# A change to a kernel

A Trainium2 kernel in raw Bass. Each change is traced through the code before it is run; then its result is given, and at the end why.

## The inputs

From the reference program:

~~~python
kernel_name = 'mk_conv_preact_d1_conv_nhwc768_9e1717'
_drawn_inputs = setup_inputs
def setup_inputs(seed: int = 0):
    np.random.seed(seed)
    _w = jnp.asarray
    def _rec_inputs():
        import jax
        import jax.numpy as jnp
        _gk = jax.random.key(seed)
        x = -0.0001538 + 1 * jax.random.normal(jax.random.fold_in(_gk, 1), (8, 32, 32, 768), jnp.float32)
        return x
    x = _rec_inputs()
    def _L0_conv_setup():
        import jax, jax.numpy as jnp
        import numpy as np
        B, Hs, Ws, DIM = (8, 32, 32, 768)
        NH, HD = (12, 64)
        def get_rel_pos(size, rel_pos):
            coords = jnp.arange(size)[:, None] - jnp.arange(size)[None, :] + (size - 1)
            return rel_pos[coords]
        key = jax.random.key(seed)
        ks = jax.random.split(key, 7)
        inv = 1.0 / np.sqrt(DIM)
        return {'x': jax.random.normal(ks[0], (B, Hs, Ws, DIM), jnp.float32), 'qkv_w': jax.random.normal(ks[1], (3 * DIM, DIM), jnp.float32) * inv, 'qkv_b': jax.random.normal(ks[2], (3 * DIM,), jnp.float32) * 0.02, 'proj_w': jax.random.normal(ks[3], (DIM, DIM), jnp.float32) * inv, 'proj_b': jax.random.normal(ks[4], (DIM,), jnp.float32) * 0.02, 'rel_pos_h': jax.random.normal(ks[5], (2 * Hs - 1, HD), jnp.float32) * 0.02, 'rel_pos_w': jax.random.normal(ks[6], (2 * Ws - 1, HD), jnp.float32) * 0.02}
    _L0_conv_all = _L0_conv_setup()
    _L0_conv_in = {k: v for k, v in _L0_conv_all.items() if k in ('qkv_w', 'qkv_b', 'proj_w', 'proj_b', 'rel_pos_h', 'rel_pos_w', )}
    del _L0_conv_all
    return {
        "x": x,
        "L0_conv_qkv_w": _L0_conv_in["qkv_w"],
        "L0_conv_qkv_b": _L0_conv_in["qkv_b"],
        "L0_conv_proj_w": _L0_conv_in["proj_w"],
        "L0_conv_proj_b": _L0_conv_in["proj_b"],
        "L0_conv_rel_pos_h": _L0_conv_in["rel_pos_h"],
        "L0_conv_rel_pos_w": _L0_conv_in["rel_pos_w"],
    }
def setup_inputs(seed=0):
    import zlib
    import numpy as np
    out = dict(_drawn_inputs(seed))
    spreads = {}
    factors = {'L0_conv_qkv_b': 2.739,
     'L0_conv_proj_b': 2.841,
     'L0_conv_rel_pos_h': 3.294,
     'L0_conv_rel_pos_w': 2.838}
    for name, (base, spread) in spreads.items():
        noise = np.random.default_rng([zlib.crc32(name.encode()), seed]).standard_normal(out[name].shape)
        drawn = base * np.exp(spread * noise) if base else spread * noise
        out[name] = jnp.asarray(drawn.astype(out[name].dtype))
    for name, factor in factors.items():
        out[name] = (out[name] * factor).astype(out[name].dtype)
    return out
~~~

## The kernel

This version passes the check below. Parts that the changes do not touch are left out, as marked.

~~~python
from contextlib import ExitStack
import numpy as np
import concourse.bass as bass
from concourse import mybir
F32 = mybir.dt.float32
F32R = mybir.dt.float32r
ACT = mybir.ActivationFunctionType
ALU = mybir.AluOpType
AX_X = mybir.AxisListType.X
P = 128
B, HS, WS, C = 8, 32, 32, 768
T = HS * WS
HALF = T // 2
NH, D = 12, 64
NPAIR = NH // 2
NIT = B * NPAIR
CB = C // P
KB = T // P
NREL = 2 * HS - 1
GROUP = C // 32
PER_GROUP = GROUP // CB
EPS = 1e-5
SCALE = float(D) ** -0.5
def positive(value):
    return not isinstance(value, int) or value > 0
def words(ap):
    return ap.bitcast(F32)
def project_qkv(nc, x_t, w_t, bias_cols, group_mean, qk_hi, qk_lo, v_rows):
    QK = 2 * CB
    VN = C // 2
    VG = 2 * (HALF // P)
    NG = QK + VG
    BANKS, SLOTS = 5, 4
    with ExitStack() as ctx:
        sb = lambda name, shape, dt: ctx.enter_context(nc.sbuf_tensor(name, shape, dt))
        sem = lambda name: ctx.enter_context(nc.semaphore(name))
# ... lines 37 to 54 left out
        ps = ctx.enter_context(nc.psum_tensor("ps_qkv", [P, BANKS, HALF], F32))
        ps_stat = ctx.enter_context(nc.psum_tensor("ps_stat", [P, HALF], F32))
# ... lines 57 to 119 left out
            def deviation(i):
                act.wait_ge(var_ready, i + 1)
                nc.scalar.activation(std[:, :], gvar[:, :], ACT.Sqrt).then_inc(std_ready, 1)
            def split_hi(n, h):
                act.wait_ge(x_normed, n + 1)
                nc.scalar.activation(x_hi[:, h], x_raw[:, :, h * HALF:(h + 1) * HALF], ACT.Identity).then_inc(x_hi_done, 1)
# ... lines 126 to 153 left out
        def _(dve):
# ... lines 155 to 164 left out
            STEPS = 2 * CB + 6
# ... lines 166 to 189 left out
            def normalise(n, h, i):
                dve.wait_ge(dve_step, 1 + (i + 1) * STEPS)
                if positive((n - 1) * NG):
                    dve.wait_ge(group_done, (n - 1) * NG)
                xh = x_raw[:, :, h * HALF:(h + 1) * HALF]
                nc.vector.tensor_scalar(xh, xh, gmean[:, 0:1], rstd[:, 1:2], ALU.subtract, ALU.mult).then_inc(x_normed, 1)
                dve.wait_ge(x_hi_done, n + 1)
                nc.vector.tensor_tensor(x_lo[:, h], xh, words(x_hi[:, h]), ALU.subtract).then_inc(x_lo_done, 1)
            def image(i, last):
                normalise(2 * i + 1, 1, i)
                for h in range(2):
# ... lines 201 to 203 left out
                    for g in range(QK):
# ... lines 205 to 210 left out
                        nc.vector.scalar_tensor_tensor(out_lo[:, s, :], ps[:, g % BANKS, :], bias[:, g:g + 1],
                                                       words(out_hi[:, s, :]), ALU.add, ALU.subtract).then_inc(lo_out, 1)
                    if h == 0 and not last:
                        reciprocal_deviation(i + 1)
# ... lines 215 to 223 left out
        def _(pe):
            def group_average(done, ready, col, i):
                pe.wait_ge(ready, i + 1)
                nc.tensor.matmul(ps_stat[:, 0:2], mean4[:, :], col, start=True, stop=True).then_inc(done, 1)
            def image(i, last):
                for h in range(2):
                    n = 2 * i + h
                    pe.wait_ge(x_lo_done, n + 1)
                    for g in range(NG):
                        if BANKS <= g < BANKS + QK:
                            pe.wait_ge(lo_out, n * QK + g - BANKS + 1)
                        else:
                            before = g - BANKS - QK if g >= BANKS else g - BANKS
                            pe.wait_ge(v_out, VG + n * VG + before + 1)
                        if g < QK:
                            out = ps[:, g % BANKS, :]
# ... lines 240 to 267 left out
def attend(nc, qk_hi, qk_lo, v_pairs, rel_tables, one_hots, identity, rel_scratch, den_scratch, rec_scratch, o_pairs):
    q_hi_d, k_hi_d = qk_hi
    q_lo_d, k_lo_d = qk_lo
    SLOTS = 4
    with ExitStack() as ctx:
        sb = lambda name, shape, dt: ctx.enter_context(nc.sbuf_tensor(name, shape, dt))
        pb = lambda name, shape: ctx.enter_context(nc.psum_tensor(name, shape, F32))
        sem = lambda name: ctx.enter_context(nc.semaphore(name))
        two = lambda name, shape, dt: [sb(f"{name}{i}", shape, dt) for i in range(2)]
        q_hi = two("q_hi", [P, 2, T], F32R)
        q_lo = two("q_lo", [P, 2, T], F32R)
        q_max = two("q_max", [P, 2, T], F32R)
        k_hi = two("k_hi", [P, 2, T], F32R)
        k_lo = two("k_lo", [P, 2, T], F32R)
        v = two("v", [P, KB, P], F32)
        qp_hi = sb("qp_hi", [P, T], F32R)
# ... lines 284 to 287 left out
        rel = sb("rel", [P, T], F32)
        prob = sb("prob", [P, 2, SLOTS, T], F32)
# ... lines 290 to 301 left out
        ps_s = pb("ps_s", [P, 2, T])
        ps_o = pb("ps_o", [P, T])
        aux = pb("aux", [P, T])
        own = [slice(0, D), slice(D, P)]
        h_rows = [slice(D, D + HS), slice(0, HS)]
        w_rows = [slice(D + HS, P), slice(HS, D)]
        max_row = [slice(D, D + 1), slice(0, 1)]
        consts_in, consts_out, memsets, table_lo = sem("consts_in"), sem("consts_out"), sem("memsets"), sem("table_lo")
        qp_in, heads_in, offs_stored, rel_in, max_rows_in, o_stored = (
            sem(n) for n in ("qp_in", "heads_in", "offs_stored", "rel_in", "max_rows_in", "o_stored"))
        den_stored, den_in, rec_stored, rec_in = (sem(n) for n in ("den_stored", "den_in", "rec_stored", "rec_in"))
        offs_done, offs_out = sem("offs_done"), sem("offs_out")
        q_copied, rel_hi_done, rel_lo_done = sem("q_copied"), sem("rel_hi_done"), sem("rel_lo_done")
        tile_done, max_done, max_ready, max_t_ps, max_t_done = (
            sem(n) for n in ("tile_done", "max_done", "max_ready", "max_t_ps", "max_t_done"))
        s_done, exp_done, pv_done = sem("s_done"), sem("exp_done"), sem("pv_done")
        sums = [sem("sum0"), sem("sum1")]
        den_done, den_out, rec_small, raw_out, o_done = (
            sem(n) for n in ("den_done", "den_out", "rec_small", "raw_out", "o_done"))
        block = ctx.enter_context(nc.Block())
        SCORES = 2 * KB
        TILES = 2 * 2 * KB
        PER_STEP = (0, 0, 5, 5, 5, 5, 6, 6)
        FIRST_TILE = [sum(PER_STEP[:kb]) for kb in range(KB)]
        MEMSETS = 7
        CONSTS_OUT = 9
        def pairs(engine, pair):
            for n in range(3):
                pair(n, n % 2)
            with engine.Fori(1, NIT // 2 - 2) as j:
                pair(2 * j + 1, 1)
                pair(2 * j + 2, 0)
            for n in range(NIT - 3, NIT):
                pair(n, n % 2)
        def before(n, end):
            return not isinstance(n, int) or n < end
        @block.sync
        def _(sp):
            sp.wait_ge(memsets, 1)
            for a, table in enumerate(rel_tables):
                for e in range(2):
                    sp.dma_start(offs[own[e], 0, a * P + e * D:a * P + e * D + NREL], table).then_inc(consts_in, 16)
            for e in range(2):
                sp.dma_start(rel[own[e], :], one_hots).then_inc(consts_in, 16)
            sp.dma_start(ident[:, :], identity).then_inc(consts_in, 16)
            def load_qp(n):
                sp.dma_start(words(qp_hi[:, :]), q_hi_d[n]).then_inc(qp_in, 16)
                sp.dma_start(words(qp_lo[:, :]), q_lo_d[n]).then_inc(qp_in, 16)
            def load_heads(n, s):
                for dst, src in ((q_hi, q_hi_d), (k_hi, k_hi_d), (q_lo, q_lo_d), (k_lo, k_lo_d)):
                    for e in range(2):
                        sp.dma_start(words(dst[s][own[e], e, :]), src[n][own[e], :]).then_inc(heads_in, 16)
                sp.dma_start(v[s][:, :, :], v_pairs[n]).then_inc(heads_in, 16)
            def store_offs(n, s):
                sp.wait_ge(offs_out, 4 * (n + 1))
                for a in range(2):
                    sp.dma_start(rel_scratch[s, a], offs[:, a, :]).then_inc(offs_stored, 16)
            def load_rel(n, s):
                sp.wait_ge(offs_stored, 32 * (n + 1))
                for a, rows in enumerate((h_rows, w_rows)):
                    for e in range(2):
                        src = bass.AP(rel_scratch.tensor, ((2 * s + a) * P + e * D) * T, [[T, HS], [T + WS, HS], [1, WS]])
                        sp.dma_start(rel[rows[e], :].rearrange("p (a b) -> p a b", b=WS), src).then_inc(rel_in, 16)
            def load_max_rows(n, s):
                sp.wait_ge(max_t_done, n + 1)
                for e in range(2):
                    dst = words(q_max[s][max_row[e], e, :]).rearrange("p (a b) -> p a b", b=P)
                    sp.dma_start(dst, words(mx_t[e * KB:(e + 1) * KB, :])).then_inc(max_rows_in, 16)
            def reshape_denominators(n):
                sp.wait_ge(den_out, n + 1)
                sp.dma_start(den_scratch, den[0:P:D, :]).then_inc(den_stored, 16)
                sp.wait_ge(den_stored, 16 * (n + 1))
                sp.dma_start(den_cols[:, :], den_scratch.rearrange("e (p j) -> (e p) j", j=2 * T // P)).then_inc(den_in, 16)
                sp.wait_ge(rec_small, n + 1)
                sp.dma_start(rec_scratch.rearrange("e (p j) -> (e p) j", j=2 * T // P), rec_cols[:, :]).then_inc(rec_stored, 16)
                if positive(n):
                    sp.wait_ge(o_done, n)
                sp.wait_ge(rec_stored, 16 * (n + 1))
                for e in range(2):
                    src = bass.AP(rec_scratch.tensor, e * T, [[0, D], [1, T]])
                    sp.dma_start(rec[own[e], :], src).then_inc(rec_in, 16)
            def store_o(n):
                sp.wait_ge(o_done, n + 1)
                sp.dma_start(o_pairs[n], o[:, :]).then_inc(o_stored, 16)
            load_qp(0)
            sp.wait_ge(memsets, MEMSETS)
            load_heads(0, 0)
            store_offs(0, 0)
            load_qp(1)
            sp.wait_ge(consts_out, CONSTS_OUT)
            load_rel(0, 0)
            store_offs(1, 1)
            load_qp(2)
            sp.wait_ge(rel_lo_done, 4)
            load_rel(1, 1)
            load_max_rows(0, 0)
            def pair(n, s):
                if before(n, NIT - 2):
                    store_offs(n + 2, s)
                if before(n, NIT - 1):
                    if positive(KB * n):
                        sp.wait_ge(pv_done, KB * n)
                    load_heads(n + 1, 1 - s)
                if before(n, NIT - 2):
                    sp.wait_ge(rel_lo_done, 4 * (n + 2))
                if before(n, NIT - 3):
                    load_qp(n + 3)
                if before(n, NIT - 2):
                    load_rel(n + 2, s)
                if positive(n):
                    reshape_denominators(n - 1)
                    store_o(n - 1)
                if before(n, NIT - 1):
                    load_max_rows(n + 1, 1 - s)
            pairs(sp, pair)
            reshape_denominators(NIT - 1)
            store_o(NIT - 1)
            sp.wait_ge(o_stored, 16 * NIT)
        @block.gpsimd
        def _(pool):
            nc.gpsimd.memset(offs[:, 0, 0:2 * P], 0.0).then_inc(memsets, 1)
            nc.gpsimd.memset(ones[:, :], 1.0).then_inc(memsets, 1)
            for s in range(2):
                nc.gpsimd.memset(words(k_lo[s][:, :, :]), 0.0).then_inc(memsets, 1)
                nc.gpsimd.memset(words(q_max[s][:, :, :]), 0.0).then_inc(memsets, 1)
            nc.gpsimd.memset(mx[:, :], 0.0).then_inc(memsets, 1)
            def pair(n, s):
                for kb in range(1, KB):
                    pool.wait_ge(exp_done, SCORES * n + 2 * kb + 1)
                    if kb == 1:
                        if positive(n):
                            pool.wait_ge(den_done, n)
                        nc.gpsimd.tensor_tensor(prob_sum[:, 0, :], prob[:, 0, 0, :], prob[:, 0, 1, :], ALU.add).then_inc(sums[0], 1)
                    else:
                        pool.wait_ge(sums[0], (KB - 1) * n + kb - 1)
                        nc.gpsimd.tensor_tensor(prob_sum[:, 0, :], prob_sum[:, 0, :], prob[:, 0, kb % SLOTS, :],
                                                ALU.add).then_inc(sums[0], 1)
            pairs(pool, pair)
        @block.scalar
        def _(act):
            act.wait_ge(consts_in, 16 * 7)
            nc.scalar.activation(rel_hi[:, :, :], offs[:, 0, 0:2 * P], ACT.Identity).then_inc(consts_out, 1)
            for s in range(2):
                for e in range(2):
                    nc.scalar.activation(k_hi[s][own[1 - e], e, :], rel[own[1 - e], :], ACT.Identity).then_inc(consts_out, 1)
            act.wait_ge(memsets, MEMSETS)
            for s in range(2):
                for e in range(2):
                    nc.scalar.activation(k_lo[s][max_row[e], e, :], rel[max_row[e], :], ACT.Identity,
                                         scale=0.0, bias=1.0).then_inc(consts_out, 1)
            act.wait_ge(table_lo, 1)
            def copy_offs(n):
                for c in range(4):
                    act.wait_ge(offs_done, 4 * n + c + 1)
                    if c == 0 and positive(n):
                        act.wait_ge(offs_stored, 32 * n)
                    nc.scalar.activation(offs[:, c // 2, (c % 2) * HALF:(c % 2 + 1) * HALF],
                                         aux[:, (c % 2) * HALF:(c % 2 + 1) * HALF], ACT.Identity).then_inc(offs_out, 1)
            def rel_high(n, s, e):
                if e == 0:
                    act.wait_ge(rel_in, 64 * (n + 1))
                nc.scalar.activation(q_hi[s][h_rows[e], e, :], rel[h_rows[e], :], ACT.Identity).then_inc(rel_hi_done, 1)
                nc.scalar.activation(q_hi[s][w_rows[e], e, :].rearrange("p (h w) -> p h w", w=WS),
                                     rel[w_rows[e], :].rearrange("p (w h) -> p h w", h=HS), ACT.Identity).then_inc(rel_hi_done, 1)
            def copy_q(n, s):
                act.wait_ge(heads_in, 16 * 9 * (n + 1))
                for e in range(2):
                    nc.scalar.activation(q_max[s][own[e], e, :], words(q_hi[s][own[e], e, :]), ACT.Identity).then_inc(q_copied, 1)
            def copy_output(n):
                act.wait_ge(pv_done, KB * (n + 1))
                if positive(n):
                    act.wait_ge(o_done, n)
                nc.scalar.activation(raw[:, :], ps_o[:, :], ACT.Identity).then_inc(raw_out, 1)
            def copy_denominators(n):
                act.wait_ge(den_done, n + 1)
                if positive(n):
                    act.wait_ge(den_stored, 16 * n)
                nc.scalar.activation(den[:, :], aux[:, :], ACT.Identity).then_inc(den_out, 1)
            copy_offs(0)
            copy_offs(1)
            rel_high(0, 0, 0)
            rel_high(0, 0, 1)
            copy_q(0, 0)
            def pair(n, s):
                if before(n, NIT - 2):
                    copy_offs(n + 2)
                for kb in range(KB):
                    for e in range(2):
                        act.wait_ge(s_done, SCORES * n + 2 * kb + e + 1)
                        if positive(KB * n + kb - SLOTS + 1):
                            act.wait_ge(pv_done, KB * n + kb - SLOTS + 1)
                            summed = max(kb - SLOTS, 1) if kb >= SLOTS else kb - SLOTS + 1
                            act.wait_ge(sums[e], (KB - 1) * n + summed)
                        nc.scalar.activation(prob[:, e, kb % SLOTS, :], ps_s[:, e, :], ACT.Exp).then_inc(exp_done, 1)
                    if kb < 2 and before(n, NIT - 1):
                        rel_high(n + 1, 1 - s, kb)
                    if kb == 0 and positive(n):
                        copy_output(n - 1)
                    if kb == 1 and positive(n):
                        copy_denominators(n - 1)
                    if kb == 2 and before(n, NIT - 1):
                        copy_q(n + 1, 1 - s)
            pairs(act, pair)
            copy_output(NIT - 1)
            copy_denominators(NIT - 1)
        @block.vector
        def _(dve):
            dve.wait_ge(consts_out, 1)
            nc.vector.tensor_tensor(rel_lo[:, :, :].rearrange("p a b -> p (a b)"), offs[:, 0, 0:2 * P],
                                    words(rel_hi[:, :, :]).rearrange("p a b -> p (a b)"), ALU.subtract).then_inc(table_lo, 1)
            dve.wait_ge(memsets, MEMSETS)
            def rel_low(n, s, e):
                dve.wait_ge(rel_hi_done, 4 * n + 2 * e + 2)
                nc.vector.tensor_tensor(q_lo[s][h_rows[e], e, :], rel[h_rows[e], :], words(q_hi[s][h_rows[e], e, :]),
                                        ALU.subtract).then_inc(rel_lo_done, 1)
                q_lo_w, q_hi_w = (x[s][w_rows[e], e, :].rearrange("p (h w) -> p h w", w=WS) for x in (q_lo, q_hi))
                nc.vector.tensor_tensor(q_lo_w, rel[w_rows[e], :].rearrange("p (w h) -> p h w", h=HS), words(q_hi_w),
                                        ALU.subtract).then_inc(rel_lo_done, 1)
            def row_max(n, t):
                dve.wait_ge(tile_done, TILES * n + t + 1)
                if t == 0 and positive(n):
                    dve.wait_ge(max_ready, n)
                nc.vector.reduce_max(half_max[:, t:t + 1], aux[:, (t % 2) * HALF:(t % 2 + 1) * HALF], AX_X).then_inc(max_done, 1)
            def negate_max(n):
                dve.wait_ge(max_done, TILES * (n + 1))
                if positive(n):
                    dve.wait_ge(max_t_ps, n)
                nc.vector.reduce_max(mx[:, 0:2 * KB], half_max[:, :].rearrange("p (t h) -> p t h", h=2), AX_X).then_inc(max_ready, 1)
                dve.wait_ge(max_t_ps, n + 1)
                if positive(n):
                    dve.wait_ge(max_rows_in, 32 * n)
                nc.vector.tensor_scalar(mx_t[:, :], aux[0:2 * KB, 0:P], -1.0, None, ALU.mult).then_inc(max_t_done, 1)
            def add(n, kb):
                dve.wait_ge(exp_done, SCORES * n + 2 * kb + 2)
                if kb == 1:
                    if positive(n):
                        dve.wait_ge(den_done, n)
                    nc.vector.tensor_tensor(prob_sum[:, 1, :], prob[:, 1, 0, :], prob[:, 1, 1, :], ALU.add).then_inc(sums[1], 1)
                else:
                    dve.wait_ge(sums[1], (KB - 1) * n + kb - 1)
                    nc.vector.tensor_tensor(prob_sum[:, 1, :], prob_sum[:, 1, :], prob[:, 1, kb % SLOTS, :],
                                            ALU.add).then_inc(sums[1], 1)
            def invert_denominators(n):
                dve.wait_ge(den_in, 16 * (n + 1))
                if positive(n):
                    dve.wait_ge(rec_stored, 16 * n)
                nc.vector.reciprocal(rec_cols[:, :], den_cols[:, :]).then_inc(rec_small, 1)
            def normalise(n):
                dve.wait_ge(rec_in, 32 * (n + 1))
                dve.wait_ge(raw_out, n + 1)
                if positive(n):
                    dve.wait_ge(o_stored, 16 * n)
                nc.vector.tensor_tensor(o[:, :], raw[:, :], rec[:, :], ALU.mult).then_inc(o_done, 1)
            rel_low(0, 0, 0)
            rel_low(0, 0, 1)
            for t in range(TILES):
                row_max(0, t)
            negate_max(0)
            def pair(n, s):
                for kb in range(KB):
                    if kb >= 2:
                        add(n, kb - 1)
                    elif kb == 0 and positive(n):
                        add(n - 1, KB - 1)
                    if kb < 2 and before(n, NIT - 1):
                        rel_low(n + 1, 1 - s, kb)
                    if before(n, NIT - 1):
                        for t in range(FIRST_TILE[kb], FIRST_TILE[kb] + PER_STEP[kb]):
                            row_max(n + 1, t)
                    if kb == 3 and positive(n):
                        invert_denominators(n - 1)
                    if kb == 6 and positive(n):
                        normalise(n - 1)
                if before(n, NIT - 1):
                    negate_max(n + 1)
# ... lines 577 to 579 left out
            normalise(NIT - 1)
        @block.tensor
        def _(pe):
            def offsets(n):
                pe.wait_ge(qp_in, 32 * (n + 1))
                for c in range(4):
                    a, half = c // 2, c % 2
                    if c < 2:
                        if positive(n - 1):
                            pe.wait_ge(max_t_done, n - 1)
                        elif isinstance(n, int) and n == 1:
                            pe.wait_ge(offs_out, 4)
                    else:
                        pe.wait_ge(offs_out, 4 * n + c - 1)
                    for j, (table, q) in enumerate(((rel_hi, qp_hi), (rel_hi, qp_lo), (rel_lo, qp_hi))):
                        if a == 0:
                            moving = q[:, half * HALF:(half + 1) * HALF]
                        else:
                            moving = q[:, :].rearrange("p (h w) -> p w h", w=WS)[:, half * WS // 2:(half + 1) * WS // 2, :]
                        mm = nc.tensor.matmul(aux[:, half * HALF:(half + 1) * HALF], table[:, a, :], moving,
                                              start=(j == 0), stop=(j == 2))
                    mm.then_inc(offs_done, 1)
            def max_tile(n, s, t):
                e, qb, half = t // (2 * KB), t // 2 % KB, t % 2
                if t == 0:
                    if before(n, NIT - 1):
                        pe.wait_ge(offs_out, 4 * (n + 2))
                    if positive(n - 1):
                        pe.wait_ge(den_out, n - 1)
                    pe.wait_ge(heads_in, 16 * 9 * (n + 1))
                if t >= 2:
                    pe.wait_ge(max_done, TILES * n + t - 1)
                if t % (2 * KB) == 0:
                    pe.wait_ge(rel_hi_done, 4 * n + 2 * e + 2)
                mm = nc.tensor.matmul(aux[:, half * HALF:(half + 1) * HALF], q_hi[s][:, e, qb * P:(qb + 1) * P],
                                      k_hi[s][:, e, half * HALF:(half + 1) * HALF], start=True, stop=True)
                mm.then_inc(tile_done, 1)
            def transpose_max(n):
                pe.wait_ge(max_ready, n + 1)
                nc.tensor.transpose(aux[:, 0:P], mx[:, :], ident[:, :]).then_inc(max_t_ps, 1)
            def scores(n, s, e, kb):
                keys = slice(kb * P, (kb + 1) * P)
                if kb == 0 and e == 0:
                    pe.wait_ge(heads_in, 16 * 9 * (n + 1))
                    pe.wait_ge(rel_lo_done, 4 * (n + 1))
                    pe.wait_ge(q_copied, 2 * (n + 1))
                if positive(SCORES * n + 2 * (kb - 1) + e + 1):
                    pe.wait_ge(exp_done, SCORES * n + 2 * (kb - 1) + e + 1)
                for j, (k, q) in enumerate(((k_hi, q_hi), (k_hi, q_lo), (k_lo, q_max))):
                    if j == 2 and kb == 0 and e == 0:
                        pe.wait_ge(max_rows_in, 32 * (n + 1))
                    for half in range(2):
                        cols = slice(half * HALF, (half + 1) * HALF)
                        mm = nc.tensor.matmul(ps_s[:, e, cols], k[s][:, e, keys], q[s][:, e, cols],
                                              start=(j == 0), stop=(j == 2))
                mm.then_inc(s_done, 1)
            def values(n, s, kb, half):
                if half == 0:
                    pe.wait_ge(exp_done, SCORES * n + 2 * kb + 2)
                for e in range(2):
                    cols = slice(half * HALF, (half + 1) * HALF)
                    mm = nc.tensor.matmul(ps_o[own[e], cols], v[s][:, kb, own[e]], prob[:, e, kb % SLOTS, cols],
                                          start=(kb == 0), stop=(kb == KB - 1))
                if half == 1:
                    mm.then_inc(pv_done, 1)
            def denominators(n):
                if before(n, NIT - 3):
                    pe.wait_ge(offs_out, 4 * (n + 4))
                if before(n, NIT - 1):
                    pe.wait_ge(max_t_done, n + 2)
                for e in range(2):
                    pe.wait_ge(sums[e], (KB - 1) * (n + 1))
                for half in range(2):
                    for e in range(2):
                        cols = slice(half * HALF, (half + 1) * HALF)
                        mm = nc.tensor.matmul(aux[own[e], cols], ones[:, :], prob_sum[:, e, cols], start=True, stop=True)
                mm.then_inc(den_done, 1)
            pe.wait_ge(memsets, MEMSETS)
            pe.wait_ge(consts_out, CONSTS_OUT)
            pe.wait_ge(table_lo, 1)
            offsets(0)
            offsets(1)
            for t in range(TILES):
                max_tile(0, 0, t)
            transpose_max(0)
            def pair(n, s):
                if before(n, NIT - 2):
                    offsets(n + 2)
                for kb in range(KB):
                    t, tiles = FIRST_TILE[kb], PER_STEP[kb] if before(n, NIT - 1) else 0
                    scores(n, s, 0, kb)
                    for i in range(tiles - tiles // 3 - 2):
                        max_tile(n + 1, 1 - s, t + i)
                    t += max(tiles - tiles // 3 - 2, 0)
                    scores(n, s, 1, kb)
                    for i in range(tiles // 3):
                        max_tile(n + 1, 1 - s, t + i)
                    t += tiles // 3
                    if kb == 1 and positive(n):
                        denominators(n - 1)
                        pe.wait_ge(raw_out, n)
                    if kb >= 1 or positive(n):
                        m, ms, mkb = (n, s, kb - 1) if kb else (n - 1, 1 - s, KB - 1)
                        values(m, ms, mkb, 0)
                        if tiles:
                            max_tile(n + 1, 1 - s, t)
                        values(m, ms, mkb, 1)
                        if tiles:
                            max_tile(n + 1, 1 - s, t + 1)
                if before(n, NIT - 1):
                    transpose_max(n + 1)
            pairs(pe, pair)
            values(NIT - 1, 1, KB - 1, 0)
            values(NIT - 1, 1, KB - 1, 1)
            denominators(NIT - 1)
def project_out(nc, x_t, o_pairs, w_t, v_bias_cols, bias_cols, out_t):
    with ExitStack() as ctx:
        sb = lambda name, shape, dt: ctx.enter_context(nc.sbuf_tensor(name, shape, dt))
        sem = lambda name: ctx.enter_context(nc.semaphore(name))
# ... lines 699 to 708 left out
        ps = ctx.enter_context(nc.psum_tensor("ps_y", [P, CB, HALF], F32))
# ... lines 710 to 717 left out
        def _(sp):
            sp.dma_start(v_bias[:, :], v_bias_cols).then_inc(bias_in, 16)
            sp.dma_start(bias[:, :], bias_cols).then_inc(bias_in, 16)
            sp.dma_start(w_raw[:, :, :], w_t.rearrange("(k p) n -> p k n", p=P)).then_inc(w_in, 16)
            def load(i, h):
                cols = slice(h * HALF, (h + 1) * HALF)
                sp.dma_start(o_raw[:, h], o_pairs[i].rearrange("j p t -> p j t")[:, :, cols]).then_inc(o_in[h], 16)
                sp.dma_start(x_res[:, h], x_t[i].rearrange("(k p) t -> p k t", p=P)[:, :, cols]).then_inc(x_in[h], 16)
            load(0, 0)
            load(0, 1)
            def image(i, last):
                for h in range(2):
                    n = 2 * i + h
                    for g in range(CB):
                        sp.wait_ge(y_done, n * CB + g + 1)
                        sp.dma_start(out_t[i, g * P:(g + 1) * P, h * HALF:(h + 1) * HALF], y[:, g, :]).then_inc(y_stored[g], 16)
                    if not last:
                        sp.wait_ge(o_lo_done, n + 1)
                        load(i + 1, h)
            image(0, False)
            with sp.Fori(1, B - 1) as i:
                image(i, False)
            image(B - 1, True)
            for g in range(CB):
                sp.wait_ge(y_stored[g], 16 * 2 * B)
        @block.scalar
        def _(act):
            act.wait_ge(w_in, 16)
            nc.scalar.activation(w_hi[:, :, :], w_raw[:, :, :], ACT.Identity).then_inc(w_hi_done, 1)
            act.wait_ge(bias_in, 32)
            def split_hi(i, h, n):
                act.wait_ge(o_in[h], 16 * (i + 1))
                if not (isinstance(n, int) and n < 2):
                    act.wait_ge(block_done, (n - 1) * CB)
                for k in range(CB):
                    nc.scalar.activation(o_hi[:, h, k, :], o_raw[:, h, k, :], ACT.Identity,
                                         bias=v_bias[:, k:k + 1]).then_inc(o_hi_done, 1)
            split_hi(0, 0, 0)
            split_hi(0, 1, 1)
            with act.Fori(0, B - 1) as i:
                for h in range(2):
                    split_hi(i + 1, h, 2 * i + 2 + h)
        @block.vector
        def _(dve):
            dve.wait_ge(w_hi_done, 1)
            nc.vector.tensor_tensor(w_lo[:, :, :], w_raw[:, :, :], words(w_hi[:, :, :]), ALU.subtract).then_inc(w_lo_done, 1)
            dve.wait_ge(bias_in, 32)
            def split_lo(n, h):
# ... lines 766 to 781 left out
            def image(i):
                for h in range(2):
                    finish(i, 2 * i + h, h)
                    split_lo(2 * i + h + 2, h)
# ... lines 786 to 791 left out
        def _(pe):
            pe.wait_ge(w_lo_done, 1)
            def image(i, first):
                for h in range(2):
                    n = 2 * i + h
                    pe.wait_ge(o_lo_done, n + 1)
                    for g in range(CB):
                        if not (first and h == 0):
                            pe.wait_ge(y_done, (n - 1) * CB + g + 1)
                        cols = slice(g * P, (g + 1) * P)
                        for k in range(CB):
                            for j, (w, o) in enumerate(((w_hi, o_hi), (w_hi, o_lo), (w_lo, o_hi))):
                                mm = nc.tensor.matmul(ps[:, g, :], w[:, k, cols], o[:, h, k, :],
                                                      start=(k == 0 and j == 0), stop=(k == CB - 1 and j == 2))
                        mm.then_inc(block_done, 1)
            image(0, True)
            with pe.Fori(1, B) as i:
                image(i, False)
def build(nc, io):
    scratch = lambda name, shape: nc.dram_tensor(name, shape, F32, kind="Internal").ap()
# ... lines 812 to 834 left out
def kernel(x, L0_conv_qkv_w, L0_conv_qkv_b, L0_conv_proj_w, L0_conv_proj_b, L0_conv_rel_pos_h, L0_conv_rel_pos_w):
    import concourse.bacc as bacc
    from concourse.bass_utils import run_bass_kernel_spmd
    cols = lambda v: np.ascontiguousarray(np.asarray(v).reshape(-1, P).T)
# ... lines 839 to 851 left out
    io = {n: nc.dram_tensor(n, a.shape, F32, kind="ExternalInput").ap() for n, a in arrays.items()}
    io["out_t"] = nc.dram_tensor("out_t", (B, C, T), F32, kind="ExternalOutput").ap()
# ... lines 854 to 858 left out
~~~

## The check

Each version is built for the chip and then run in the instruction-level simulator with its race detector on. The run must end, and the outputs must be finite and agree with the reference within bounds. A version can fail by a data race, a semaphore race, a deadlock, NaN or inf, wrong values, a read of memory that it has not written, or a refusal by the build. The simulator fills memory that was never written with NaN and refuses most reads of bytes that still belong to an earlier tile.

## Change 1, to the kernel above

~~~diff
--- before.py
+++ after.py
@@ -307,11 +307,12 @@
         w_rows = [slice(D + HS, P), slice(HS, D)]
         max_row = [slice(D, D + 1), slice(0, 1)]
         consts_in, consts_out, memsets, table_lo = sem("consts_in"), sem("consts_out"), sem("memsets"), sem("table_lo")
-        qp_in, heads_in, offs_stored, rel_in, max_rows_in, o_stored = (
-            sem(n) for n in ("qp_in", "heads_in", "offs_stored", "rel_in", "max_rows_in", "o_stored"))
+        qp_in, hi_in, lo_v_in, offs_stored, rel_in, max_rows_in, o_stored = (
+            sem(n) for n in ("qp_in", "hi_in", "lo_v_in", "offs_stored", "rel_in", "max_rows_in", "o_stored"))
         den_stored, den_in, rec_stored, rec_in = (sem(n) for n in ("den_stored", "den_in", "rec_stored", "rec_in"))
         offs_done, offs_out = sem("offs_done"), sem("offs_out")
-        q_copied, rel_hi_done, rel_lo_done = sem("q_copied"), sem("rel_hi_done"), sem("rel_lo_done")
+        q_copied, rel_hi_done = sem("q_copied"), sem("rel_hi_done")
+        rel_lo_done = [sem("rel_lo_done0"), sem("rel_lo_done1")]
         tile_done, max_done, max_ready, max_t_ps, max_t_done = (
             sem(n) for n in ("tile_done", "max_done", "max_ready", "max_t_ps", "max_t_done"))
         s_done, exp_done, pv_done = sem("s_done"), sem("exp_done"), sem("pv_done")
@@ -321,7 +322,7 @@
         block = ctx.enter_context(nc.Block())
         SCORES = 2 * KB
         TILES = 2 * 2 * KB
-        PER_STEP = (0, 0, 5, 5, 5, 5, 6, 6)
+        PER_STEP = (0, 3, 5, 5, 5, 6, 6, 2)
         FIRST_TILE = [sum(PER_STEP[:kb]) for kb in range(KB)]
         MEMSETS = 7
         CONSTS_OUT = 9
@@ -333,6 +334,14 @@
                 pair(2 * j + 2, 0)
             for n in range(NIT - 3, NIT):
                 pair(n, n % 2)
+        def rel_low(engine, n, s, e, axis):
+            engine.wait_ge(rel_hi_done, 4 * n + 2 * e + 1 + axis)
+            if axis == 0:
+                low, raw_rows, high = q_lo[s][h_rows[e], e, :], rel[h_rows[e], :], words(q_hi[s][h_rows[e], e, :])
+            else:
+                low, high = (x[s][w_rows[e], e, :].rearrange("p (h w) -> p h w", w=WS) for x in (q_lo, q_hi))
+                raw_rows, high = rel[w_rows[e], :].rearrange("p (w h) -> p h w", h=HS), words(high)
+            engine.tensor_tensor(low, raw_rows, high, ALU.subtract).then_inc(rel_lo_done[e], 1)
         def before(n, end):
             return not isinstance(n, int) or n < end
         @block.sync
@@ -347,11 +356,16 @@
             def load_qp(n):
                 sp.dma_start(words(qp_hi[:, :]), q_hi_d[n]).then_inc(qp_in, 16)
                 sp.dma_start(words(qp_lo[:, :]), q_lo_d[n]).then_inc(qp_in, 16)
-            def load_heads(n, s):
-                for dst, src in ((q_hi, q_hi_d), (k_hi, k_hi_d), (q_lo, q_lo_d), (k_lo, k_lo_d)):
+            def load_high(n, s):
+                for e in range(2):
+                    for dst, src in ((q_hi, q_hi_d), (k_hi, k_hi_d)):
+                        sp.dma_start(words(dst[s][own[e], e, :]), src[n][own[e], :]).then_inc(hi_in, 16)
+            def load_low(n, s):
+                for dst, src in ((q_lo, q_lo_d), (k_lo, k_lo_d)):
                     for e in range(2):
-                        sp.dma_start(words(dst[s][own[e], e, :]), src[n][own[e], :]).then_inc(heads_in, 16)
-                sp.dma_start(v[s][:, :, :], v_pairs[n]).then_inc(heads_in, 16)
+                        sp.dma_start(words(dst[s][own[e], e, :]), src[n][own[e], :]).then_inc(lo_v_in, 16)
+            def load_v(n, s):
+                sp.dma_start(v[s][:, :, :], v_pairs[n]).then_inc(lo_v_in, 16)
             def store_offs(n, s):
                 sp.wait_ge(offs_out, 4 * (n + 1))
                 for a in range(2):
@@ -385,31 +399,41 @@
                 sp.dma_start(o_pairs[n], o[:, :]).then_inc(o_stored, 16)
             load_qp(0)
             sp.wait_ge(memsets, MEMSETS)
-            load_heads(0, 0)
+            load_high(0, 0)
+            load_qp(1)
             store_offs(0, 0)
-            load_qp(1)
             sp.wait_ge(consts_out, CONSTS_OUT)
             load_rel(0, 0)
+            load_low(0, 0)
+            load_v(0, 0)
             store_offs(1, 1)
             load_qp(2)
-            sp.wait_ge(rel_lo_done, 4)
+            for e in range(2):
+                sp.wait_ge(rel_lo_done[e], 2)
             load_rel(1, 1)
             load_max_rows(0, 0)
             def pair(n, s):
+                if before(n, NIT - 1):
+                    if positive(SCORES * n):
+                        sp.wait_ge(s_done, SCORES * n)
+                    load_high(n + 1, 1 - s)
                 if before(n, NIT - 2):
                     store_offs(n + 2, s)
                 if before(n, NIT - 1):
+                    load_low(n + 1, 1 - s)
                     if positive(KB * n):
                         sp.wait_ge(pv_done, KB * n)
-                    load_heads(n + 1, 1 - s)
+                    load_v(n + 1, 1 - s)
+                if positive(n):
+                    reshape_denominators(n - 1)
                 if before(n, NIT - 2):
-                    sp.wait_ge(rel_lo_done, 4 * (n + 2))
+                    for e in range(2):
+                        sp.wait_ge(rel_lo_done[e], 2 * (n + 2))
                 if before(n, NIT - 3):
                     load_qp(n + 3)
                 if before(n, NIT - 2):
                     load_rel(n + 2, s)
                 if positive(n):
-                    reshape_denominators(n - 1)
                     store_o(n - 1)
                 if before(n, NIT - 1):
                     load_max_rows(n + 1, 1 - s)
@@ -425,8 +449,12 @@
                 nc.gpsimd.memset(words(k_lo[s][:, :, :]), 0.0).then_inc(memsets, 1)
                 nc.gpsimd.memset(words(q_max[s][:, :, :]), 0.0).then_inc(memsets, 1)
             nc.gpsimd.memset(mx[:, :], 0.0).then_inc(memsets, 1)
+            rel_low(pool, 0, 0, 1, 0)
+            rel_low(pool, 0, 0, 1, 1)
             def pair(n, s):
                 for kb in range(1, KB):
+                    if kb in (4, 5) and before(n, NIT - 1):
+                        rel_low(pool, n + 1, 1 - s, 1, kb - 4)
                     pool.wait_ge(exp_done, SCORES * n + 2 * kb + 1)
                     if kb == 1:
                         if positive(n):
@@ -450,8 +478,8 @@
                     nc.scalar.activation(k_lo[s][max_row[e], e, :], rel[max_row[e], :], ACT.Identity,
                                          scale=0.0, bias=1.0).then_inc(consts_out, 1)
             act.wait_ge(table_lo, 1)
-            def copy_offs(n):
-                for c in range(4):
+            def copy_offs(n, chunks=range(4)):
+                for c in chunks:
                     act.wait_ge(offs_done, 4 * n + c + 1)
                     if c == 0 and positive(n):
                         act.wait_ge(offs_stored, 32 * n)
@@ -464,7 +492,7 @@
                 nc.scalar.activation(q_hi[s][w_rows[e], e, :].rearrange("p (h w) -> p h w", w=WS),
                                      rel[w_rows[e], :].rearrange("p (w h) -> p h w", h=HS), ACT.Identity).then_inc(rel_hi_done, 1)
             def copy_q(n, s):
-                act.wait_ge(heads_in, 16 * 9 * (n + 1))
+                act.wait_ge(hi_in, 16 * 4 * (n + 1))
                 for e in range(2):
                     nc.scalar.activation(q_max[s][own[e], e, :], words(q_hi[s][own[e], e, :]), ACT.Identity).then_inc(q_copied, 1)
             def copy_output(n):
@@ -482,24 +510,28 @@
             rel_high(0, 0, 0)
             rel_high(0, 0, 1)
             copy_q(0, 0)
+            def exp(n, kb, e):
+                act.wait_ge(s_done, SCORES * n + 2 * kb + e + 1)
+                if positive(KB * n + kb - SLOTS + 1):
+                    act.wait_ge(pv_done, KB * n + kb - SLOTS + 1)
+                    summed = max(kb - SLOTS, 1) if kb >= SLOTS else kb - SLOTS + 1
+                    act.wait_ge(sums[e], (KB - 1) * n + summed)
+                nc.scalar.activation(prob[:, e, kb % SLOTS, :], ps_s[:, e, :], ACT.Exp).then_inc(exp_done, 1)
             def pair(n, s):
                 if before(n, NIT - 2):
-                    copy_offs(n + 2)
+                    copy_offs(n + 2, (0, 1, 2))
                 for kb in range(KB):
-                    for e in range(2):
-                        act.wait_ge(s_done, SCORES * n + 2 * kb + e + 1)
-                        if positive(KB * n + kb - SLOTS + 1):
-                            act.wait_ge(pv_done, KB * n + kb - SLOTS + 1)
-                            summed = max(kb - SLOTS, 1) if kb >= SLOTS else kb - SLOTS + 1
-                            act.wait_ge(sums[e], (KB - 1) * n + summed)
-                        nc.scalar.activation(prob[:, e, kb % SLOTS, :], ps_s[:, e, :], ACT.Exp).then_inc(exp_done, 1)
-                    if kb < 2 and before(n, NIT - 1):
-                        rel_high(n + 1, 1 - s, kb)
+                    exp(n, kb, 0)
+                    if kb == 0 and before(n, NIT - 2):
+                        copy_offs(n + 2, (3,))
+                    if kb == 1 and positive(n):
+                        copy_denominators(n - 1)
+                    exp(n, kb, 1)
                     if kb == 0 and positive(n):
                         copy_output(n - 1)
-                    if kb == 1 and positive(n):
-                        copy_denominators(n - 1)
-                    if kb == 2 and before(n, NIT - 1):
+                    if kb in (0, 2) and before(n, NIT - 1):
+                        rel_high(n + 1, 1 - s, kb // 2)
+                    if kb == 3 and before(n, NIT - 1):
                         copy_q(n + 1, 1 - s)
             pairs(act, pair)
             copy_output(NIT - 1)
@@ -510,13 +542,6 @@
             nc.vector.tensor_tensor(rel_lo[:, :, :].rearrange("p a b -> p (a b)"), offs[:, 0, 0:2 * P],
                                     words(rel_hi[:, :, :]).rearrange("p a b -> p (a b)"), ALU.subtract).then_inc(table_lo, 1)
             dve.wait_ge(memsets, MEMSETS)
-            def rel_low(n, s, e):
-                dve.wait_ge(rel_hi_done, 4 * n + 2 * e + 2)
-                nc.vector.tensor_tensor(q_lo[s][h_rows[e], e, :], rel[h_rows[e], :], words(q_hi[s][h_rows[e], e, :]),
-                                        ALU.subtract).then_inc(rel_lo_done, 1)
-                q_lo_w, q_hi_w = (x[s][w_rows[e], e, :].rearrange("p (h w) -> p h w", w=WS) for x in (q_lo, q_hi))
-                nc.vector.tensor_tensor(q_lo_w, rel[w_rows[e], :].rearrange("p (w h) -> p h w", h=HS), words(q_hi_w),
-                                        ALU.subtract).then_inc(rel_lo_done, 1)
             def row_max(n, t):
                 dve.wait_ge(tile_done, TILES * n + t + 1)
                 if t == 0 and positive(n):
@@ -552,8 +577,8 @@
                 if positive(n):
                     dve.wait_ge(o_stored, 16 * n)
                 nc.vector.tensor_tensor(o[:, :], raw[:, :], rec[:, :], ALU.mult).then_inc(o_done, 1)
-            rel_low(0, 0, 0)
-            rel_low(0, 0, 1)
+            rel_low(dve, 0, 0, 0, 0)
+            rel_low(dve, 0, 0, 0, 1)
             for t in range(TILES):
                 row_max(0, t)
             negate_max(0)
@@ -563,14 +588,15 @@
                         add(n, kb - 1)
                     elif kb == 0 and positive(n):
                         add(n - 1, KB - 1)
-                    if kb < 2 and before(n, NIT - 1):
-                        rel_low(n + 1, 1 - s, kb)
+                    if kb == 0 and before(n, NIT - 1):
+                        rel_low(dve, n + 1, 1 - s, 0, 0)
+                        rel_low(dve, n + 1, 1 - s, 0, 1)
                     if before(n, NIT - 1):
                         for t in range(FIRST_TILE[kb], FIRST_TILE[kb] + PER_STEP[kb]):
                             row_max(n + 1, t)
                     if kb == 3 and positive(n):
                         invert_denominators(n - 1)
-                    if kb == 6 and positive(n):
+                    if kb == 5 and positive(n):
                         normalise(n - 1)
                 if before(n, NIT - 1):
                     negate_max(n + 1)
@@ -580,9 +606,9 @@
             normalise(NIT - 1)
         @block.tensor
         def _(pe):
-            def offsets(n):
+            def offsets(n, chunks=range(4)):
                 pe.wait_ge(qp_in, 32 * (n + 1))
-                for c in range(4):
+                for c in chunks:
                     a, half = c // 2, c % 2
                     if c < 2:
                         if positive(n - 1):
@@ -606,7 +632,7 @@
                         pe.wait_ge(offs_out, 4 * (n + 2))
                     if positive(n - 1):
                         pe.wait_ge(den_out, n - 1)
-                    pe.wait_ge(heads_in, 16 * 9 * (n + 1))
+                    pe.wait_ge(hi_in, 16 * 4 * (n + 1))
                 if t >= 2:
                     pe.wait_ge(max_done, TILES * n + t - 1)
                 if t % (2 * KB) == 0:
@@ -617,22 +643,25 @@
             def transpose_max(n):
                 pe.wait_ge(max_ready, n + 1)
                 nc.tensor.transpose(aux[:, 0:P], mx[:, :], ident[:, :]).then_inc(max_t_ps, 1)
-            def scores(n, s, e, kb):
+            def scores(n, s, e, kb, j):
                 keys = slice(kb * P, (kb + 1) * P)
-                if kb == 0 and e == 0:
-                    pe.wait_ge(heads_in, 16 * 9 * (n + 1))
-                    pe.wait_ge(rel_lo_done, 4 * (n + 1))
-                    pe.wait_ge(q_copied, 2 * (n + 1))
-                if positive(SCORES * n + 2 * (kb - 1) + e + 1):
-                    pe.wait_ge(exp_done, SCORES * n + 2 * (kb - 1) + e + 1)
-                for j, (k, q) in enumerate(((k_hi, q_hi), (k_hi, q_lo), (k_lo, q_max))):
-                    if j == 2 and kb == 0 and e == 0:
-                        pe.wait_ge(max_rows_in, 32 * (n + 1))
-                    for half in range(2):
-                        cols = slice(half * HALF, (half + 1) * HALF)
-                        mm = nc.tensor.matmul(ps_s[:, e, cols], k[s][:, e, keys], q[s][:, e, cols],
-                                              start=(j == 0), stop=(j == 2))
-                mm.then_inc(s_done, 1)
+                if j == 0:
+                    if kb == 0 and e == 0:
+                        pe.wait_ge(lo_v_in, 16 * 5 * (n + 1))
+                        for i in range(2):
+                            pe.wait_ge(rel_lo_done[i], 2 * (n + 1))
+                        pe.wait_ge(q_copied, 2 * (n + 1))
+                    if positive(SCORES * n + 2 * (kb - 1) + e + 1):
+                        pe.wait_ge(exp_done, SCORES * n + 2 * (kb - 1) + e + 1)
+                if j == 2 and kb == 0 and e == 0:
+                    pe.wait_ge(max_rows_in, 32 * (n + 1))
+                k, q = ((k_hi, q_hi), (k_hi, q_lo), (k_lo, q_max))[j]
+                for half in range(2):
+                    cols = slice(half * HALF, (half + 1) * HALF)
+                    mm = nc.tensor.matmul(ps_s[:, e, cols], k[s][:, e, keys], q[s][:, e, cols],
+                                          start=(j == 0), stop=(j == 2))
+                if j == 2:
+                    mm.then_inc(s_done, 1)
             def values(n, s, kb, half):
                 if half == 0:
                     pe.wait_ge(exp_done, SCORES * n + 2 * kb + 2)
@@ -662,32 +691,47 @@
             for t in range(TILES):
                 max_tile(0, 0, t)
             transpose_max(0)
+            def first_step(n, s):
+                more = before(n, NIT - 2)
+                if more:
+                    offsets(n + 2, (0, 1))
+                for e in range(2):
+                    scores(n, s, e, 0, 0)
+                    scores(n, s, e, 0, 1)
+                for e in range(2):
+                    if more:
+                        offsets(n + 2, (2 + e,))
+                    scores(n, s, e, 0, 2)
+                if positive(n):
+                    values(n - 1, 1 - s, KB - 1, 0)
+                    values(n - 1, 1 - s, KB - 1, 1)
+            def step(n, s, kb):
+                t, last = FIRST_TILE[kb], FIRST_TILE[kb] + PER_STEP[kb] if before(n, NIT - 1) else 0
+                def tile():
+                    nonlocal t
+                    if t < last:
+                        max_tile(n + 1, 1 - s, t)
+                        t += 1
+                for e in range(2):
+                    for j in range(3):
+                        if (3 * e + j) % 2 == 0 and kb > 1:
+                            tile()
+                        scores(n, s, e, kb, j)
+                    if e == 0 and kb == 1 and positive(n):
+                        denominators(n - 1)
+                if kb == 1 and positive(n):
+                    pe.wait_ge(raw_out, n)
+                tile()
+                values(n, s, kb - 1, 0)
+                if kb == KB - 1 and before(n, NIT - 1):
+                    transpose_max(n + 1)
+                tile()
+                values(n, s, kb - 1, 1)
+                tile()
             def pair(n, s):
-                if before(n, NIT - 2):
-                    offsets(n + 2)
-                for kb in range(KB):
-                    t, tiles = FIRST_TILE[kb], PER_STEP[kb] if before(n, NIT - 1) else 0
-                    scores(n, s, 0, kb)
-                    for i in range(tiles - tiles // 3 - 2):
-                        max_tile(n + 1, 1 - s, t + i)
-                    t += max(tiles - tiles // 3 - 2, 0)
-                    scores(n, s, 1, kb)
-                    for i in range(tiles // 3):
-                        max_tile(n + 1, 1 - s, t + i)
-                    t += tiles // 3
-                    if kb == 1 and positive(n):
-                        denominators(n - 1)
-                        pe.wait_ge(raw_out, n)
-                    if kb >= 1 or positive(n):
-                        m, ms, mkb = (n, s, kb - 1) if kb else (n - 1, 1 - s, KB - 1)
-                        values(m, ms, mkb, 0)
-                        if tiles:
-                            max_tile(n + 1, 1 - s, t)
-                        values(m, ms, mkb, 1)
-                        if tiles:
-                            max_tile(n + 1, 1 - s, t + 1)
-                if before(n, NIT - 1):
-                    transpose_max(n + 1)
+                first_step(n, s)
+                for kb in range(1, KB):
+                    step(n, s, kb)
             pairs(pe, pair)
             values(NIT - 1, 1, KB - 1, 0)
             values(NIT - 1, 1, KB - 1, 1)
~~~

### Trace

1. The hunks in order.
- `heads_in` becomes `hi_in` and `lo_v_in`; `rel_lo_done` becomes a list of two.
- `PER_STEP` is now (0,3,5,5,5,6,6,2).
- A shared `rel_low(engine, ...)` writes `q_lo`, with e=0 on vector and e=1 on gpsimd.
- `load_heads` splits into `load_high` (4 DMAs), `load_low` (4) and `load_v` (1).
- The sync prologue is reordered: `load_qp(1)` moves above `store_offs(0, 0)`. Inside `pair`, `load_high` moves to the front and `reshape_denominators` moves up.
- Pool gains `rel_low` at kb 4 and 5.
- Scalar splits `copy_offs` into chunks and moves `rel_high`, `copy_denominators` and `copy_q`.
- Vector moves `rel_low`, and moves `normalise` to kb 5.
- Tensor splits `scores` by j and adds `first_step` and `step`.

2. Tile counts. 0+3+5+5+5+6+6+2 = 32 = TILES, and FIRST_TILE is 0,0,3,8,13,18,24,30. In `step`, kb=1 calls `tile()` three times. For kb>1 there are three calls where 3e+j is 0, 2 or 4, plus three later, so at most six. At kb=7 tiles 30 and 31 go in the score section, before `transpose_max`. The counts agree.

3. `rel_low` semaphores. The threshold `4 * n + 2 * e + 1 + axis` gives 1, 2, 3, 4 for n=0, in the order `rel_high` increments. `rel_lo_done[0]` is raised by vector only and `[1]` by gpsimd only. Sync waits for `2 * (n + 2)` on both before `load_rel(n + 2, s)` overwrites `rel`. The operands are SBUF, which gpsimd may access, and both inputs start at the same partition. This closes.

4. `load_high(n + 1, 1 - s)` waits for `s_done` at 16n. At n=1 that is 16, so every score of pair 0 has read `q_hi[0]` and `k_hi[0]`; `copy_q(0)` precedes those scores through `q_copied`. At n=0 buffer 1 is fresh. The rel rows lie on other partitions. Closed by `sp.wait_ge(s_done, SCORES * n)`.

5. PE against scalar in the first step. Chunks 0 and 1 wait for `max_t_done`, and chunks 2 and 3 wait for offs_out 4m+1 and 4m+2. Scalar copies chunks 0, 1 and 2, then runs exp(n,0,0), then copies chunk 3. PE issues chunk 2, score e=0 j=2, chunk 3, score e=1 j=2. Each wait looks back to work already issued. The denominators come after e=0 at kb=1, and scalar copies them after exp(n,1,0). No cycle appears.

6. Sync prologue: who protects `qp_hi` and `qp_lo`? Before, `store_offs(0, 0)` began with `sp.wait_ge(offs_out, 4 * (n + 1))`, that is offs_out 4, and `load_qp(1)` came after it. offs_out 4 means all four chunks of offsets(0) had been computed from `qp_hi` and copied out. Now the order is `load_qp(0)`, `sp.wait_ge(memsets, MEMSETS)`, `load_high(0, 0)`, `load_qp(1)`, `store_offs(0, 0)`.

7. Is there a second buffer? `qp_hi = sb("qp_hi", [P, T], F32R)` is one buffer, and `load_qp` writes `qp_hi[:, :]` and `qp_lo[:, :]` whole, with no slot index. Both loads therefore write the same bytes.

8. Does any remaining wait order load_qp(1) after the readers? The one wait between is `memsets` 7, raised by gpsimd memsets of `offs`, `ones`, `k_lo`, `q_max` and `mx`. None depends on `qp_in` or `offs_done`. PE reads `qp_hi` in `offsets(0)` after `pe.wait_ge(qp_in, 32)`, and before that it must pass memsets 7, consts_out 9 and table_lo 1. Load_qp(1) is issued just after memsets 7, with no wait on any PE event. Nothing orders its write against PE's read of pair 0's data.

9. Does the queue order the two loads against each other? `load_qp(0)` is not waited on before load_qp(1) overwrites its destination. The Trainium skill's DMA page states that two DMAs through one queue are not ordered in completion, and that the completion semaphore is the ordering available. Write against write on `qp_hi` is thus unordered too.

10. The count also loses meaning: qp_in reaches 64 from four transfers, while offsets(0) waits for 32, which increments of either load can supply. Pair 0 could be computed from pair 1's q, giving wrong values as a consequence. The overlapping writes come earlier than PE's wait, which sits behind consts_out 9.

11. Steady-state qp: `load_qp(n + 3)` follows `store_offs(n + 2, s)`, whose wait is offs_out 4(n+3), so offsets(n+2) has finished. `load_qp(2)` follows `store_offs(1, 1)`. Only the first reuse lost its wait.

12. `lo_v_in` across pairs. Scores(n) wait for 80(n+1), and sync's load_low(n+1) follows `store_offs(n + 2, s)`, whose last chunk is copied after exp(n,0,0), hence after that wait. At n = NIT-2 = 46 there is no `store_offs`: in pair 46 load_low(47) needs only s_done 736, but load_v(46) was issued in pair 45, before the wait for `rec_stored` in `reshape_denominators(44)`.

13. Other waits on sync. `reshape_denominators(n - 1)` needs den_out n, rec_small n and o_done n-1, none of which depends on the later load_rel(n+2). `normalise` at kb 5 needs rec_in, issued before sync waits for gpsimd's rel_low. No deadlock appears.

14. Weighing: the displaced `load_qp(1)` overwrites a single buffer with neither the previous load nor its PE readers ordered before it, on every schedule, in the prologue. The mixed `qp_in` count is a semaphore fault that is met later. The forecast is a data race on `qp_hi`/`qp_lo`.

Verdict before the run: it fails with a data race (chance of passing: 3 in 100).

### Result

The version failed with a data race.

~~~text
RaceCondition: Single-core race (core 0)
WRITE(qp_hi) without proper synchronization with prior op WRITE(qp_hi) that updates qp_in to 16, but this WRITE only waited on qp_in >= 0. Both are SDMA packets (numbered per (queue, engine) ring, over the whole run, in the order their producers registered them): prior is packets on HWDGE queue of SP (qSPDynamicHW) engines 0,1,2,3,4,5,6,7,8,9,10,11,12,13,14,15 (#535 on engine 0); current is packets on HWDGE queue of SP (qSPDynamicHW) engines 0,1,2,3,4,5,6,7,8,9,10,11,12,13,14,15 (#541 on engine 0): same ring (engine 0), but no packet from #535 up to (not including) #541 carries DMB or WB, and  [cut]
Prior Instruction I-3938 :  SP DMACopy out=[dt.float32@qp_hi_set:[[1024, 128], [1, 1024]]] in=[dt.float32@q_hi_d_set:[[1024, 128], [1, 1024]]] queue=qSPDynamicHW mode=Copy oob_is_err=True cce_op=AluOpType.bypass single_packet=False ant_dge_precooked=True  update:S[qp_in]+=16
Current Instruction I-3945 :  SP DMACopy out=[dt.float32@qp_hi_set:[[1024, 128], [1, 1024]]] in=[dt.float32@q_hi_d_set+131072:[[1024, 128], [1, 1024]]] queue=qSPDynamicHW mode=Copy oob_is_err=True cce_op=AluOpType.bypass single_packet=False ant_dge_precooked=True  update:S[qp_in]+=16
~~~

## Trying a fix

Steps 6 to 9 found this fault: I-3945 is `load_qp(1)` (source offset 131072), I-3938 is `load_qp(0)`. The second write of `qp_hi` waited on `qp_in >= 0`; the message is cut after the ring remark. A `lo_v_in` wait is added for step 12's load_low(47) too.

~~~diff
--- before.py
+++ after.py
@@ -401,6 +401,6 @@
             sp.wait_ge(memsets, MEMSETS)
             load_high(0, 0)
+            store_offs(0, 0)
             load_qp(1)
-            store_offs(0, 0)
             sp.wait_ge(consts_out, CONSTS_OUT)
             load_rel(0, 0)
@@ -421,4 +421,5 @@
                     store_offs(n + 2, s)
                 if before(n, NIT - 1):
+                    sp.wait_ge(lo_v_in, 16 * 5 * (n + 1))
                     load_low(n + 1, 1 - s)
                     if positive(KB * n):
~~~

`store_offs(0, 0)` again waits for `offs_out` 4, so `offsets(0)` has waited for both first loads and finished reading before `load_qp(1)`. The new `lo_v_in` wait puts every increment of pair n+1 after the 80(n+1) counted ones, pair 46 included. It asks only for five transfers per pair already issued, so it adds no cycle. The main risk is a race elsewhere in the reordered schedule that the early stop hid; none shows in the printed waits. Chance of passing: 86 in 100.

The patched version failed with a data race.

~~~text
RaceCondition: Serialization hazard (Pool instruction with Q7 core 2 reading SBUF partitions 32-47 then Pool instruction with Q7 core 0 reading SBUF partitions 32-47): the earlier instruction is Pool instruction #19 and engine Pool is only synchronized with Pool instructions through #17 when the current instruction issues; two Q7 cores both reading, or both writing, the same 16 SBUF partitions at the same time can corrupt data and hang the Pool engine (seen on trn2 hardware). Make the Pool engine wait for the earlier instruction's completion before it issues the current one.
Earlier instruction:
I-4345 :  PL TensorTensor wait:S[sum0]>=3 out=[dt.float32@prob_sum_set:[[2048, 128], [1, 1024]]] in=[dt.float32@prob_sum_set:[[2048, 128], [1, 1024]], dt.float32@prob_set:[[8192, 128], [1, 1024]]] op=AluOpType.add  update:S[sum0]++1
Current instruction:
[cut]
~~~

### A second try, on top of the first

The run shows that the `qp_hi` fault is gone; a fault it hid now shows. I-4345, Pool #19, is the add at kb 4, waiting for `sum0` 3. The current instruction is cut; likely it is the next in program order, `rel_low(pool, n + 1, 1 - s, 1, 1)` at kb 5. Cores count from the operand's start partition: the full add gives partitions 32-47 to core 2, but `w_rows[1]` starts at 32 and gives them to core 0. Its only wait, `rel_hi_done`, reaches no further than #17. Moving `rel_low` to Pool set this off. The same overlap stands after it: the kb 5 add waits for `sums[0]`, not for that `rel_low`. Both sides need a completion wait. In the prologue, `rel_hi_done` follows `memsets` 7 and the first add follows `rel_lo_done`.

~~~diff
--- before.py
+++ after.py
@@ -456,5 +456,7 @@
                 for kb in range(1, KB):
                     if kb in (4, 5) and before(n, NIT - 1):
+                        pool.wait_ge(sums[0], (KB - 1) * n + kb - 1)
                         rel_low(pool, n + 1, 1 - s, 1, kb - 4)
+                        pool.wait_ge(rel_lo_done[1], 2 * (n + 1) + kb - 3)
                     pool.wait_ge(exp_done, SCORES * n + 2 * kb + 1)
                     if kb == 1:
~~~

Before the kb 5 call the new wait asks for `sums[0]` 7n+4, which the kb 4 add raises; after it, `rel_lo_done[1]` must reach 2n+4, the count that this call raises. At kb 4 the counts are 7n+3 and 2n+3. Each wait looks back to an earlier Pool instruction, so no deadlock is added. Both orders across the differing core maps are closed. What remains is the risk of another hidden race in later pairs. Chance of passing: 88 in 100.

The patched version passed the check.

The pass confirms both orders together; it was not run on a chip. The Pool waits cure the kb 5 overlap but add more order than needed: at kb 4 both operands start at partition 0, so the core map matches, and neither of the two waits around that call is needed. Try 1's "none shows in the printed waits" is false: the kb 5 `rel_low` showed it. No run tested the `lo_v_in` wait alone, so it is unproven.

## Why change 1 failed

One buffer loaded twice needs a wait between the loads. The rule comes from the first message and the Trainium skill's DMA page: two DMAs on one queue are not ordered in completion, and by the page the completion semaphore is the ordering available. Before the change, the wait inside `store_offs(0, 0)` protected these lines. A chip is exposed too: pair 0's query data can be lost or mixed with pair 1's (not run).

The second fault has its own rule. The Trainium skill's GPSIMD page says that consecutive Pool instructions are no barrier between Q7 cores. Cores are counted from the operand's start partition, so two instructions with different starts can put two cores on the same 16 partitions. Before the change all four `rel_low` instructions of a pair ran on vector, and the Pool sums all started at partition 0.

The trace in hindsight. The forecast was right about the first report. Steps 6 to 9 decided it. The PE reads of step 8 and the `qp_in` count of step 10 are real in the code but were not what a run reported.

Step 3's "This closes" covers counts and operands and leaves out the Pool neighbours of the new instructions. That is where the second race lay, hidden until the first was cured; the patched version adds waits on `sums[0]` and `rel_lo_done[1]` around them.

Step 12 found no `store_offs` at n = 46. At n = 46, pair 46 itself waits only for `s_done` 16 × 46 = 736 before `load_low(47)`, while `scores` of pair 46 waits for `lo_v_in` 80 × 47 = 3760. The increments of pair 47 are then not ordered after that wait, but sync issued `load_v(46)` before its wait for `rec_stored` in `reshape_denominators(44)`. The patched version also makes sync wait for the same 3760 first. No run reported a fault there.

To carry over. When a prologue's DMA loads are reordered, find for each load into a single buffer the wait that proves the previous load landed and its readers finished. That wait may sit inside a neighbouring helper, here `store_offs`, and moving a load ahead of the helper drops it. When work moves to Pool, compare the start partitions of its operands with those of the Pool instructions before and after it that no wait already orders against it, and wait wherever the core maps differ on shared partitions that both read or both write.
